# A change to a kernel

A Trainium2 kernel in raw Bass. Each change is traced through the code before it is run; then its result is given, and at the end why.

## The inputs

The reference program's inputs, by name, type and shape:

~~~text
x: float32 [4, 256, 128]
ctx_512: float32 [4, 256, 64]
L0_attn_in_w_cls: float32 [384, 128]
L0_attn_in_b_cls: float32 [384]
L0_attn_out_w_cls: float32 [128, 128]
L0_attn_out_b_cls: float32 [128]
L0_attn_in_w_loc: float32 [384, 128]
L0_attn_in_b_loc: float32 [384]
L0_attn_out_w_loc: float32 [128, 128]
L0_attn_out_b_loc: float32 [128]
L0_xattn_Wk: float32 [128, 128]
L0_xattn_bk: float32 [128]
L0_xattn_Wq: float32 [128, 128]
L0_xattn_bq: float32 [128]
L0_xattn_Wv: float32 [128, 128]
L0_xattn_bv: float32 [128]
L0_xattn_Wck: float32 [64, 128]
L0_xattn_bck: float32 [128]
L0_xattn_Wcq: float32 [128, 128]
L0_xattn_bcq: float32 [128]
L0_xattn_Wcv: float32 [64, 128]
L0_xattn_bcv: float32 [128]
L0_xattn_Wp: float32 [128, 128]
L0_xattn_bp: float32 [128]
L0_ffn_norm_weight: float32 [128]
L0_ffn_router_weight: float32 [16, 128]
L0_ffn_router_bias: float32 [16]
L0_ffn_fc1_weight: float32 [16, 512, 128]
L0_ffn_fc1_bias: float32 [16, 512]
L0_ffn_fc2_weight: float32 [16, 128, 512]
L0_ffn_fc2_bias: float32 [16, 128]
L1_attn_w_ln_z: float32 [128, 128]
L1_attn_b_ln_z: float32 [128]
L1_attn_w_dt: float32 [128, 128]
L1_attn_b_dt: float32 [128]
L1_attn_w_y: float32 [128, 128]
L1_attn_b_y: float32 [128]
L1_attn_w_yact: float32 [128, 128]
L1_attn_b_yact: float32 [128]
L1_attn_h0: float32 [128]
L1_attn_w_fc: float32 [512, 128]
L1_attn_b_fc: float32 [512]
L1_attn_w_fcact: float32 [512, 128]
L1_attn_b_fcact: float32 [512]
L1_attn_w_out: float32 [128, 512]
L1_attn_b_out: float32 [128]
L1_attn_g_sio: float32 [128]
L1_attn_g_ffn: float32 [128]
L1_xattn_Wq: float32 [128, 128]
L1_xattn_bq: float32 [128]
L1_xattn_Wk: float32 [64, 128]
L1_xattn_bk: float32 [128]
L1_xattn_Wv: float32 [64, 128]
L1_xattn_bv: float32 [128]
L1_xattn_Wo: float32 [128, 128]
L1_xattn_bo: float32 [128]
L1_ffn_Wr: float32 [128, 8]
L1_ffn_W1: float32 [8, 128, 192]
L1_ffn_W2: float32 [8, 192, 128]
L1_ffn_W3: float32 [8, 128, 192]
~~~

## The kernel

This version passes the check below. Parts that the changes do not touch are left out, as marked.

~~~python
import concourse.bass as bass
from concourse import mybir
from contextlib import ExitStack
F32 = mybir.dt.float32
BF16 = mybir.dt.bfloat16
U32 = mybir.dt.uint32
ALU = mybir.AluOpType
ACT = mybir.ActivationFunctionType
AX = mybir.AxisListType
BATCH, SEQ, D = 4, 256, 128
CTX_D = 64
HEADS, HD = 16, 8
WIN = 16
P = 128
TILES = BATCH * SEQ // P
TOK = BATCH * SEQ
QT = SEQ // P
E0, F0 = 16, 512
CAP = TOK // E0
PAIRS = E0 // 2
FT = F0 // P
E1, F1 = 8, 192
HT = E1 * F1 // P
# ... lines 24 to 41 left out
HALF = HEADS // 2
# ... lines 43 to 46 left out
LW = P + WIN
# ... lines 48 to 59 left out
    def __init__(self, kind, b, name, qT, kvT, rows, w, cols, vrow, out=None, first=None):
        self.kind, self.b, self.name = kind, b, name
        self.qT, self.kvT, self.rows = qT, kvT, rows
# ... lines 63 to 68 left out
def memory(nc, ctx):
# ... lines 70 to 73 left out
    m.last_loaded = ctx.enter_context(nc.semaphore("last_loaded"))
    m.stage_sems = []
    m.dve_done, m.dve_count = ctx.enter_context(nc.semaphore("dve_done")), [0]
    def sb(name, shape, dt=F32):
        return ctx.enter_context(nc.sbuf_tensor(name, shape, dt))
    m.sb = sb
    m.bank = [ctx.enter_context(nc.psum_tensor(f"bank{i}", [P, 512], F32)) for i in range(8)]
# ... lines 81 to 86 left out
    m.rows = sb("rows", [P, len(ROWS), D])
# ... lines 88 to 91 left out
    m.fcw = sb("fcw", [P, E0 * F0])
# ... lines 93 to 95 left out
    m.arena = sb("arena", [P, 20480])
    a = m.arena
    bf = lambda lo, n: a[:, lo:lo + n].bitcast(BF16)
# ... lines 99 to 103 left out
    m.ident = sb("ident", [P, P])
    m.identb = sb("identb", [P, P], BF16)
# ... lines 106 to 118 left out
    m.hid = sb("hid", [P, 2, 512])
# ... lines 120 to 147 left out
def chain(engine, sem, count=None):
    count = [0] if count is None else count
    def link(ins):
        count[0] += 1
        ins.then_inc(sem, 1)
        engine.wait_ge(sem, count[0])
    return link
class ClassToken:
    def __init__(self, nc, m, dram, ctx):
        self.nc, self.m, self.dram = nc, m, dram
        def sem(n):
            m.stage_sems.append(nc.alloc_semaphore("pre_" + n))
            return m.stage_sems[-1]
        sb = lambda n, s, d=F32: ctx.enter_context(nc.sbuf_tensor("pre_" + n, s, d))
# ... lines 162 to 164 left out
        self.s_k, self.s_ke, self.s_v, self.s_ve, self.s_q, self.s_qe, self.s_sc, self.s_nm, self.s_ex, self.s_pn = [
            sem(n) for n in ("k", "ke", "v", "ve", "q", "qe", "sc", "nm", "ex", "pn")]
# ... lines 167 to 180 left out
    def sync(self, sp, slot):
        m, dram = self.m, self.dram
        if slot == 0:
# ... lines 184 to 189 left out
            sp.dma_start(m.rows[:, :, :].rearrange("p r d -> p (r d)"),
                         dram["rows"].to_broadcast([P, len(ROWS) * D])).then_inc(self.in_rows, 16)
# ... lines 192 to 195 left out
        if slot in S_LOADS:
            i = S_LOADS.index(slot)
            if i == 0:
                sp.wait_ge(self.m1_full, self.m1_no["cls", 1] + 1)
            if i < FC_PARTS:
                part = slice(i * E0 * F0 // FC_PARTS, (i + 1) * E0 * F0 // FC_PARTS)
                sp.dma_start(m.fcw[:, part], dram["fc1T"][:, part]).then_inc(m.fc_loaded, 16)
# ... lines 203 to 208 left out
    def gpsimd(self, pool, slot):
# ... lines 210 to 218 left out
        def select(t, keep, fill, base, cm, pattern):
            step(g.affine_select(out=t, in_=t, compare_op=keep, fill=fill, base=base,
                                 pattern=pattern, channel_multiplier=cm))
# ... lines 222 to 256 left out
    def tensor(self, pe, slot):
        m, t, B = self.m, self.nc.tensor, self.m.bank
# ... lines 259 to 262 left out
        if slot == S_CLS[0]:
            t.matmul(B[3][:, 0:BATCH], w128(m, "cls_q"), m.xT[0][:, 0:TOK:SEQ], start=True, stop=True).then_inc(self.s_q, 1)
# ... lines 265 to 270 left out
        if slot == S_CLS[1]:
# ... lines 272 to 274 left out
            for b in range(BATCH):
                t.matmul(B[3 + b // 2][0:HEADS, (b % 2) * SEQ:(b % 2 + 1) * SEQ], self.qblk[:, b, :],
                         self.kc[:, b * SEQ:(b + 1) * SEQ], start=True, stop=True).then_inc(self.s_sc, 1)
            pe.wait_ge(self.s_ve, 2)
        if slot == S_CLS[2]:
            pe.wait_ge(self.halves, len(H128) + len(H64))
            pe.wait_ge(self.m1_read, self.m1_no["cls", 0])
# ... lines 282 to 285 left out
            ins.then_inc(self.m1_full, 1)
        if slot == S_CLS[3]:
            pe.wait_ge(self.m1_read, self.m1_no["cls", 1])
# ... lines 289 to 292 left out
            ins.then_inc(self.m1_full, 1)
        if slot == S_CLS[4]:
            pe.wait_ge(self.m1_read, self.m1_no["cls", 2])
# ... lines 296 to 298 left out
            ins.then_inc(self.m1_full, 1)
    def scalar(self, act, slot):
        m, s, B = self.m, self.nc.scalar, self.m.bank
        link = chain(act, self.achain, self.act_count)
# ... lines 303 to 312 left out
        if slot == S_CLS[1] + 5:
# ... lines 314 to 317 left out
            s.copy(self.rd[:, :], self.den[:, :]).then_inc(self.s_ex, 1)
    def vector(self, dve, slot):
        m, v, B = self.m, self.nc.vector, self.m.bank
        link = chain(dve, m.dve_done, m.dve_count)
        if slot == 0:
            for side, value in ((0, 0.0), (1, BF16_ONES)):
                v.memset(m.stack_sides[:, :, side, :], value).then_inc(self.rest, 1)
# ... lines 325 to 327 left out
        if slot == S_CLS[0] + 1:
# ... lines 329 to 332 left out
            v.tensor_tensor(self.qblk[:, :, :], self.hmask[:, :].unsqueeze(1).broadcast_to([P, BATCH, HEADS]),
                            self.q4[:, :].unsqueeze(2).broadcast_to([P, BATCH, HEADS]), ALU.mult).then_inc(self.s_qe, 1)
            dve.wait_ge(self.in_rows, 16)
            for c in range(2):
                dve.wait_ge(self.s_v, 4 * c + 4)
                v.tensor_tensor(self.vc[:, 4 * c:4 * c + 4, :], B[2 + 3 * c][:, :].rearrange("p (t e) -> p t e", e=D),
                                row(m, "cls_v").unsqueeze(1).broadcast_to([P, 4, D]), ALU.add).then_inc(self.s_ve, 1)
# ... lines 340 to 348 left out
        if slot == S_CLS[1] + 6:
            dve.wait_ge(self.s_ex, 1)
            link(v.reciprocal(self.negm[:, :], self.rd[:, :]))
            v.tensor_tensor(self.pc[:, :, :], self.pc[:, :, :], self.negm[:, :].unsqueeze(2).broadcast_to([HEADS, BATCH, SEQ]),
                            ALU.mult).then_inc(self.s_pn, 1)
        if slot == S_CLS[2] + 1:
            dve.wait_ge(self.m1_full, self.m1_no["cls", 0] + 1)
            v.tensor_copy(self.pcT[:, :, :], B[7][:, 0:TILES * HEADS].rearrange("p (t h) -> p t h", h=HEADS)).then_inc(self.m1_read, 1)
        if slot == S_CLS[3] + 1:
            dve.wait_ge(self.m1_full, self.m1_no["cls", 1] + 1)
            v.tensor_tensor(self.cx[:, :, :], B[7][:, 0:BATCH * HEADS].rearrange("p (b h) -> p b h", h=HEADS),
                            self.hmask[:, :].unsqueeze(1).broadcast_to([P, BATCH, HEADS]), ALU.mult).then_inc(self.m1_read, 1)
            dve.wait_ge(self.m1_read, self.m1_no["cls", 1] + 1)
            v.tensor_reduce(self.cc[:, :], self.cx[:, :, :], AX.X, ALU.add).then_inc(self.s_cxe, 1)
        if slot == S_CLS[4] + 1:
            dve.wait_ge(self.m1_full, self.m1_no["cls", 2] + 1)
            v.tensor_tensor(m.cls_z[:, :, :], B[7][0:1, :].rearrange("p (b d) -> p b d", d=D),
                            m.x[0][0:1, 0:TILES:QT, :], ALU.add).then_inc(self.m1_read, 1)
            dve.wait_ge(self.m1_read, self.m1_no["cls", 2] + 1)
# ... lines 368 to 387 left out
S_WEIGHTS = 16 + S_X1T + 5
S_COMB = 99
# ... lines 390 to 392 left out
def stack_rest(nc, m, sem):
    for side, value in ((0, 0.0), (1, BF16_ONES)):
        nc.gpsimd.memset(m.stack_sides[:, :, side, :], value).then_inc(sem, 1)
def q_then_k(parts, a, b):
    view = parts[:, :, :, :]
    (row, _), (term, _), (half, _), _ = view.ap
    return bass.AP(view.tensor, view.offset + term * a, [[row, P], [term * (b - a) + half, 2], [1, SEQ]])
def stack_rows(m, n, h, side, rows):
    base = P // 2 * (h // HALF)
    return m.stack[n % 4][base:base + rows, h % HALF, side, :]
def keep_warm(nc, m, bank, times):
    for _ in range(times):
        nc.tensor.matmul(bank[:, :], m.identb[:, :], m.causal_qk[:, 0:4, :], start=True, stop=True)
def clear_values(nc, m, link, sem):
    v = nc.vector
    link(v.memset(m.arena[:, 16384:20480], 0.0))
# ... lines 409 to 414 left out
def attention_pipeline(nc, m, jobs, tag, max_banks, side=None, cleared=False, fill=16):
    ctx = ExitStack()
    side = side(ctx) if side else None
# ... lines 418 to 425 left out
    B = m.bank
# ... lines 427 to 433 left out
    def kept_by(engine, n, heads=HEADS):
        return (sum(e == engine for j in jobs[:n] for _, e in masked[j.kind])
# ... lines 436 to 439 left out
    m1 = sorted([(start[n] + S_OUT, "a_out", n) for n in outs] + [(start[n] + S_SHIFT, "shift", n) for n in range(NJ)]
                + [(start[n] + S_V, "v", n) for n in range(NJ)] + (side.uses if side else []))
    for uses in (m0, m1):
        assert len({slot for slot, _, _ in uses}) == len(uses), "two uses of a shared bank in one slot"
    m0_no = {(s, n): i for i, (_, s, n) in enumerate(m0)}
    m1_no = {(s, n): i for i, (_, s, n) in enumerate(m1)}
    with ctx:
        def sem(n):
            m.stage_sems.append(nc.alloc_semaphore(tag + n))
            return m.stage_sems[-1]
        m0_full, m0_read, m1_full, m1_read = sem("m0_full"), sem("m0_read"), sem("m1_full"), sem("m1_read")
        stack = [sem(f"stack{i}") for i in range(4)]
        shift = [sem(f"shift{i}") for i in range(4)]
        high_in, split, v_in = sem("high_in"), sem("split"), sem("v_in")
        max_mm, max_read, scores, exps, pv_done = sem("max_mm"), sem("max_read"), sem("scores"), sem("exps"), sem("pv_done")
        nm_split, nm_rem, nmT_in = sem("nm_split"), sem("nm_rem"), sem("nmT_in")
        ot_in, y_ready, yT_in, x1_ready, x1T_in = sem("ot_in"), sem("y_ready"), sem("yT_in"), sem("x1_ready"), sem("x1T_in")
        res_ready, var_ready, rstd_ready, veps_ready = sem("res_ready"), sem("var_ready"), sem("rstd_ready"), sem("veps_ready")
# ... lines 458 to 464 stand in the diff
        def early(slot, offset):
            return begin.index(slot - offset) if slot - offset in begin else None
        def inside(slot, offset):
            for n, first in enumerate(start):
                if 0 <= slot - offset - first < 16:
                    return n, slot - offset - first
            return None, 0
        def shift_rows(sp, n):
# ... lines 473 to 476 left out
        def stack_terms(sp, n, step):
            if step == 0:
                if n >= 4:
                    sp.wait_ge(scores, 16 * (n - 3))
                sp.wait_ge(high_in, n + 1)
            else:
                sp.wait_ge(split, TERMS * n + (4 if step == 1 else 6))
# ... lines 484 to 487 left out
        def _(sp):
            for slot in range(slots):
                if side:
                    side.sync(sp, slot)
# ... lines 492 to 494 left out
                for step, (offset, _) in enumerate(S_STACK):
# ... lines 496 to 501 left out
        def _(pool):
            g = nc.gpsimd
            two = [P, 2, SEQ]
            def splitting(n, step):
# ... lines 506 to 508 left out
                if step == 0:
                    pool.wait_ge(high_in, n + 1)
                    g.tensor_tensor(parts[:, 4], src, parts[:, 0], ALU.subtract).then_inc(split, 1)
                if step == 1:
                    g.tensor_copy(parts[:, 3:6:2, 0, :], parts[:, 0, 0:1, :].broadcast_to(two)).then_inc(split, 1)
                    g.tensor_copy(parts[:, 1:3, 1, :], parts[:, 0, 1:2, :].broadcast_to(two)).then_inc(split, 1)
                if step == 2:
                    pool.wait_ge(split, TERMS * n + 1)
                    g.tensor_copy(q_then_k(parts, 1, 3), parts[:, 4]).then_inc(split, 1)
                if step == 3:
                    g.tensor_tensor(rem, src, parts[:, 0], ALU.subtract).then_inc(split, 1)
                if step == 4:
                    pool.wait_ge(split, TERMS * n + 5)
                    g.tensor_tensor(q_then_k(parts, 2, 5), rem, parts[:, 4], ALU.subtract).then_inc(split, 1)
                    pool.wait_ge(split, TERMS * n + 6)
                if step == 5 and j.out:
                    if j.out["wait"] is not None:
                        pool.wait_ge(x1_ready, j.out["wait"])
                    t = slice(QT * j.b, QT * j.b + QT)
                    g.tensor_tensor(m.xres[:, t, :], j.out["x"][:, t, :],
                                    row(m, j.out["bias"]).unsqueeze(1).broadcast_to([P, QT, D]),
                                    ALU.add).then_inc(res_ready, 1)
                    pool.wait_ge(res_ready, out_no[n] + 1)
            windows = [0]
            def keep_window(n, h):
# ... lines 534 to 536 left out
                g.affine_select(out=first, in_=first, compare_op=ALU.is_ge, fill=0.0, base=-1,
                                pattern=[[0, WIN + 1]], channel_multiplier=1).then_inc(window, 1)
                pool.wait_ge(window, 2 * windows[0] + 1)
                g.affine_select(out=part, in_=part, compare_op=ALU.is_ge, fill=0.0, base=WIN,
                                pattern=[[-WIN, QT], [1, LW]], channel_multiplier=-1).then_inc(window, 1)
                pool.wait_ge(window, 2 * windows[0] + 2)
                g.affine_select(out=part, in_=part, compare_op=ALU.is_ge, fill=0.0, base=WIN,
                                pattern=[[WIN, QT], [-1, LW]], channel_multiplier=1).then_inc(kept, 1)
                windows[0] += 1
            def keep_past(n, h):
                pool.wait_ge(exps, 16 * n + h + 1)
                part = m.prob[h % 8].rearrange("p (k c) -> p k c", k=2)[:, :, 0:P]
                g.affine_select(out=part, in_=part, compare_op=ALU.is_ge, fill=0.0, base=0,
                                pattern=[[0, 2], [1, P]], channel_multiplier=-1).then_inc(kept, 1)
            for slot in range(slots):
# ... lines 552 to 563 left out
                if n is not None and jobs[n].out:
                    i = out_no[n]
                    pool.wait_ge(var_ready, i + 1)
                    g.tensor_scalar(m.veps[:, 0:QT], m.mv[:, 0:QT, 1], LN_EPS, None, ALU.add).then_inc(veps_ready, 1)
# ... lines 568 to 572 left out
        def _(pe):
            t = nc.tensor
            for slot in range(slots):
# ... lines 576 to 578 left out
                if n is not None and jobs[n].out:
                    u = m1_no["a_out", n]
                    if u:
                        pe.wait_ge(m1_read, u)
# ... lines 583 to 586 left out
                    ins.then_inc(m1_full, 1)
                n = early(slot, S_QK)
                if n is not None:
# ... lines 590 to 593 left out
                    if j.out_of is not None:
                        pe.wait_ge(x1T_in, j.out_of)
                    sl = slice(j.b * SEQ, (j.b + 1) * SEQ)
                    t.matmul(M0[:, 0:SEQ], j.w[0], j.qT[:, sl], start=True, stop=True)
                    t.matmul(M0[:, SEQ:2 * SEQ], j.w[1], j.kvT[0:j.rows, sl], start=True, stop=True).then_inc(m0_full, 1)
                n = at(slot, S_SHIFT)
                if n is not None:
                    u = m1_no["shift", n]
                    if u:
                        pe.wait_ge(m1_read, u)
# ... lines 604 to 607 left out
                    ins.then_inc(m1_full, 1)
                n = at(slot, S_V)
                if n is not None:
                    j = jobs[n]
                    u = m1_no["v", n]
                    if u:
                        pe.wait_ge(m1_read, u)
                    for k in range(QT):
                        lo = j.b * SEQ + k * P
                        ins = t.matmul(M1[:, k * D:(k + 1) * D], j.kvT[0:j.rows, lo:lo + P], j.w[2], start=True, stop=True)
                    ins.then_inc(m1_full, 1)
# ... lines 619 to 691 left out
                if nh is not None:
# ... lines 693 to 695 left out
                    sins.then_inc(scores, 1)
                for k in range(QT):
                    n, r = inside(slot, S_PV + k)
                    if n is not None and r % 4 == 0:
# ... lines 700 to 716 left out
                        for a, b in zip(cuts, cuts[1:]):
                            for i in range(4):
                                h = 4 * g + i
                                lo = (g // 2) * SEQ
# ... lines 721 to 727 left out
        def _(act):
            s = nc.scalar
            for slot in range(slots):
# ... lines 731 to 733 left out
                if n is not None:
                    j = jobs[n]
                    act.wait_ge(m0_full, m0_no["qk", n] + 1)
                    if n >= 2:
                        act.wait_ge(split, TERMS * (n - 1))
# ... lines 739 to 744 left out
                    s.copy(m.qkl[n % 2][:, 0], m.qk32[n % 2][:, :].rearrange("p (c t) -> p c t", c=2)).then_inc(high_in, 1)
                n = at(slot, S_SHIFT + 1)
                if n is not None:
                    act.wait_ge(m1_full, m1_no["shift", n] + 1)
                    if n >= 2:
                        act.wait_ge(shift[(n - 2) % 4], 32 * ((n - 2) // 4 + 1))
                    s.copy(m.nmT[n % 2][:, :], M1[0:2 * HEADS, 0:P].bitcast(BF16)).then_inc(m1_read, 1)
                    act.wait_ge(m1_read, m1_no["shift", n] + 1)
# ... lines 753 to 784 left out
        def _(dve):
# ... lines 786 to 791 left out
            for slot in range(slots):
# ... lines 793 to 795 left out
                if n is not None:
# ... lines 797 to 800 left out
                    for k in range(QT):
                        for u in range(2):
                            heads = m.vaug[n % 4][:, k].rearrange("p (g u j) c -> p g u j c", g=2, u=2)
                            split = lambda x: x.rearrange("p (g u j d) -> p g u j d", g=2, u=2, d=HD)[:, :, u]
# ... lines 805 to 833 left out
                if n is not None and jobs[n].out:
# ... lines 835 to 838 left out
                    ts = slice(QT * j.b, QT * j.b + QT)
# ... lines 840 to 906 left out
def expert_choice(nc, m, dram):
    with ExitStack() as ctx:
        sem = lambda n: m.ctx.enter_context(nc.semaphore("moe_" + n))
        sb = lambda n, s, d=F32: ctx.enter_context(nc.sbuf_tensor("moe_" + n, s, d))
        B = m.bank
        a = m.arena
        bf = lambda lo, n: a[:, lo:lo + n].bitcast(BF16)
# ... lines 914 to 932 left out
        pick = sb("pick", [P, TILES, E0])
# ... lines 934 to 947 left out
        hid = [m.hid[:, i, :].rearrange("p (a b c) -> p a b c", a=2, c=CAP) for i in range(2)]
# ... lines 949 to 951 left out
        w_in, fc2_in, const, pchain = sem("w_in"), sem("fc2_in"), sem("const"), sem("pchain")
# ... lines 953 to 965 left out
        def _(sp):
# ... lines 967 to 976 left out
        def _(pool):
# ... lines 978 to 1002 left out
            g.affine_select(out=esel[:, :, :, :], in_=esel[:, :, :, :], compare_op=ALU.not_equal, fill=1.0, base=0,
                            pattern=[[-2, PAIRS], [-1, 2], [0, CAP]], channel_multiplier=1).then_inc(const, 1)
            pool.wait_ge(const, 4)
            for c in range(2):
                ts = slice(4 * c, 4 * c + 4)
# ... lines 1008 to 1011 left out
        def _(pe):
# ... lines 1013 to 1101 left out
        def _(act):
# ... lines 1103 to 1124 left out
        def _(dve):
# ... lines 1126 to 1181 left out
            def gate_terms():
# ... lines 1183 to 1185 left out
                v.tensor_tensor(gl[:, :, 2, :], grem[:, :, :], gl[:, :, 1, :], ALU.subtract).then_inc(gl_ready, 1)
# ... lines 1187 to 1199 left out
            def y_terms(c):
# ... lines 1201 to 1205 left out
                v.tensor_tensor(ygl[:, 2, rs], rem, ygl[:, 1, rs], ALU.subtract).then_inc(ygl_ready, 1)
            dve.wait_ge(const, 2)
            dve.wait_ge(w_in, 80)
# ... lines 1209 to 1229 left out
            def norm_half(c):
                ts = slice(4 * c, 4 * c + 4)
# ... lines 1232 to 1238 left out
                v.tensor_scalar(m.veps[:, ts], m.mv[:, ts, 1], LN_EPS, None, ALU.add).then_inc(var_ready, 1)
# ... lines 1240 to 1247 left out
def recurrence(nc, m, dram):
    with ExitStack() as ctx:
        sem = lambda n: m.ctx.enter_context(nc.semaphore("rec_" + n))
        sb = lambda n, s, d=F32: ctx.enter_context(nc.sbuf_tensor("rec_" + n, s, d))
        B = m.bank
# ... lines 1253 to 1256 left out
        hid = [a[:, 14336:16384].rearrange("p (f t) -> p f t", f=FT), a[:, 8192:10240].rearrange("p (f t) -> p f t", f=FT)]
        sq = [m.qk32[i][:, :].rearrange("p (t d) -> p t d", d=D) for i in range(2)]
        sil = [m.hid[:, i, :] for i in range(2)]
# ... lines 1260 to 1264 left out
        ffn_mm, s_in, hid_in, out_mm, var_ready, rstd_ready, zf = [sem(n) for n in (
# ... lines 1266 to 1273 left out
        def _(sp):
            sp.dma_start(m.fcw[:, 0:4608], dram["last"]).then_inc(m.last_loaded, 16)
        @block.gpsimd
        def _(pool):
# ... lines 1278 to 1291 left out
        def _(pe):
# ... lines 1293 to 1310 left out
            def unit(u):
                c, f = divmod(u, FT)
                if u >= 3:
                    pe.wait_ge(hid_in, u - 2)
# ... lines 1315 to 1317 left out
            def product(c):
                pe.wait_ge(hid_in, FT * (c + 1))
# ... lines 1320 to 1355 left out
        def _(act):
# ... lines 1357 to 1360 left out
            def silu(u):
                act.wait_ge(ffn_mm, u + 1)
                if u >= 2:
                    act.wait_ge(hid_in, u - 1)
                s.activation(sil[u % 2], B[3 + 2 * (u % 3)][:, :], ACT.Silu, bias=col(m, f"act{u % FT}")).then_inc(s_in, 1)
# ... lines 1366 to 1379 left out
            s.activation(table[:, :], ndt[:, :], ACT.Silu).then_inc(neg, 1)
# ... lines 1381 to 1388 left out
            for c in range(2):
                act.wait_ge(xt_mm, c + 1)
                s.copy(m.xT[1][:, cols(c)], B[2 + c][:, :]).then_inc(xt_in, 1)
        @block.vector
        def _(dve):
# ... lines 1394 to 1397 left out
            def squares(x, c):
                link(v.tensor_tensor(sq[c], x[:, tiles(c), :], x[:, tiles(c), :], ALU.mult))
                link(v.tensor_reduce(m.veps[:, tiles(c)], sq[c], AX.X, ALU.add))
                v.tensor_scalar(m.veps[:, tiles(c)], m.veps[:, tiles(c)], 1.0 / D, RMS_EPS, ALU.mult, ALU.add).then_inc(ms_ready, 1)
            def scaled(x, c, count):
                dve.wait_ge(rs_ready, count)
                v.tensor_tensor(xn[:, tiles(c), :], x[:, tiles(c), :], m.rstd[:, tiles(c)].unsqueeze(2).broadcast_to([P, 4, D]),
                                ALU.mult).then_inc(xn_ready, 1)
            def scans(c):
                dve.wait_ge(p_in, c + 1)
                link(v.tensor_tensor(fg[:, cols(c)], fg[:, cols(c)], zg[:, cols(c)], ALU.mult))
                for b in range(2 * c, 2 * c + 2):
                    sl = slice(b * SEQ, (b + 1) * SEQ)
                    v.tensor_tensor_scan(h[:, sl], og[:, sl], fg[:, sl], col(m, "h0"), ALU.mult, ALU.add).then_inc(h_ready, 1)
            def gate(c):
                dve.wait_ge(sg_in, c + 1)
                link(v.scalar_tensor_tensor(out=sg[:, cols(c)], in0=B[4 + 3 * c][:, :], scalar=col(m, "yact"), in1=sg[:, cols(c)],
                                            op0=ALU.add, op1=ALU.mult))
            def gated(c):
                dve.wait_ge(y_mm, c + 1)
                v.scalar_tensor_tensor(out=yT[:, cols(c)], in0=B[c][:, :], scalar=col(m, "wy"), in1=sg[:, cols(c)],
                                       op0=ALU.add, op1=ALU.mult).then_inc(y_in, 1)
            def added(c):
                dve.wait_ge(yt_mm, c + 1)
                link(v.tensor_tensor(xr[:, tiles(c), :], by_tile(B[c][:, :]), x3[:, tiles(c), :], ALU.add))
            def residual(c):
                link(v.tensor_tensor(xr[:, tiles(c), :], xr[:, tiles(c), :], x3[:, tiles(c), :], ALU.add))
                link(v.tensor_tensor(xr[:, tiles(c), :], xr[:, tiles(c), :],
                                     row(m, "mlp_out").unsqueeze(1).broadcast_to([P, 4, D]), ALU.add))
            def hidden(u):
                c, f = divmod(u, FT)
                dve.wait_ge(s_in, u + 1)
                v.scalar_tensor_tensor(out=hid[c][:, f, :], in0=B[2 + 2 * (u % 3)][:, :],
                                       scalar=col(m, f"fc{f}"), in1=sil[u % 2], op0=ALU.add, op1=ALU.mult).then_inc(hid_in, 1)
            def norm_half(c):
                dve.wait_ge(out_mm, c + 1)
                link(v.tensor_tensor(xr[:, tiles(c), :], xr[:, tiles(c), :], by_tile(B[c][:, :]), ALU.add))
# ... lines 1435 to 1439 left out
                v.tensor_scalar(m.veps[:, tiles(c)], m.mv[:, tiles(c), 1], LN_EPS, None, ALU.add).then_inc(var_ready, 1)
            def norm_out(c):
                dve.wait_ge(rstd_ready, c + 1)
                for i in range(4 * c, 4 * c + 4):
                    link(v.tensor_scalar(m.x[1][:, i, :], xr[:, i, :], m.mv[:, i, 0:1], m.rstd[:, i:i + 1], ALU.subtract, ALU.mult))
# ... lines 1445 to 1464 left out
                hidden(u)
            norm_half(0)
            norm_out(0)
            norm_half(1)
            norm_out(1)
class Router:
    def __init__(self, nc, m, out, ctx):
        self.nc, self.m, self.out = nc, m, out
# ... lines 1473 to 1483 stand in the diff
        self.idx = sb("idx", [P, TILES, 8], U32)
        self.idxf = sb("idxf", [P, TILES, 2])
        self.iota_i = sb("iota_i", [P, E1], mybir.dt.int32)
        self.iota_e = sb("iota_e", [P, E1])
        self.w = sb("w", [P, TILES, 2])
# ... lines 1489 to 1498 stand in the diff
            ins = self.nc.tensor.matmul(bank[:, i * E1:(i + 1) * E1], self.m.xT[0][:, t * P:(t + 1) * P], self.wr[:, :],
                                        start=True, stop=True)
        return ins
    def largest(self, link, t):
        v = self.nc.vector
        link(v.max(self.top[:, t, :], self.lg[:, t, :]))
        link(v.max_index(self.idx[:, t, :], self.top[:, t, :], self.lg[:, t, :]))
    def gaps(self, link, c):
        v, ts = self.nc.vector, slice(4 * c, 4 * c + 4)
        link(v.tensor_copy(self.idxf[:, ts, :], self.idx[:, ts, 0:2]))
        v.tensor_tensor(self.w[:, ts, :], self.top[:, ts, 0:2], self.top[:, ts, 0:1].broadcast_to([P, 4, 2]),
                        ALU.subtract).then_inc(self.dif, 1)
    def exponentials(self, act, c):
        ts = slice(4 * c, 4 * c + 4)
        act.wait_ge(self.dif, c + 1)
        self.nc.scalar.activation(self.w[:, ts, :], self.w[:, ts, :], ACT.Exp).then_inc(self.ex, 1)
    def weights(self, dve, link, c):
        v, ts = self.nc.vector, slice(4 * c, 4 * c + 4)
        w, den = self.w[:, ts, :], self.den[:, ts]
        dve.wait_ge(self.ex, c + 1)
        link(v.tensor_reduce(den, w, AX.X, ALU.add))
        link(v.reciprocal(den, den))
        link(v.tensor_tensor(w, w, den.unsqueeze(2).broadcast_to([P, 4, 2]), ALU.mult))
    def combination(self, dve, link, c):
        v, ts = self.nc.vector, slice(4 * c, 4 * c + 4)
        dve.wait_ge(self.iot, 2)
        for k, t in enumerate((self.comb, self.comb2)):
# ... lines 1526 to 1550 stand in the diff
            return
# ... lines 1552 to 1564 stand in the diff
            n = S_LOGITS.index(slot)
            pe.wait_ge(self.m1_read, self.m1_no["lg", n])
            pe.wait_ge(self.w_in, 16)
            pe.wait_ge(self.x1T_in, n + 1)
            self.logits(M1, n).then_inc(self.m1_full, 1)
        if slot == S_COMB:
            pe.wait_ge(self.m1_read, self.m1_no["comb", 0])
            self.turn(pe, M1, 0).then_inc(self.m1_full, 1)
    def scalar(self, act, slot):
        if slot == S_WEIGHTS + 1:
            self.exponentials(act, 0)
        if slot == S_COMB + 1:
            act.wait_ge(self.m1_full, self.m1_no["comb", 0] + 1)
            self.turned(self.m.bank[7], 0).then_inc(self.m1_read, 1)
            act.wait_ge(self.m1_read, self.m1_no["comb", 0] + 1)
            self.nc.scalar.sem_inc(self.cT_in, 1)
    def vector(self, dve, slot):
        m, v = self.m, self.nc.vector
        link = chain(dve, m.dve_done, m.dve_count)
        for n, first in enumerate(S_LOGITS):
            if slot == first + 1:
                dve.wait_ge(self.m1_full, self.m1_no["lg", n] + 1)
                v.tensor_copy(self.lg[:, QT * n:QT * n + QT, :], m.bank[7][:, 0:QT * E1].rearrange("p (t e) -> p t e", e=E1)).then_inc(self.m1_read, 1)
                dve.wait_ge(self.m1_read, self.m1_no["lg", n] + 1)
                self.largest(link, QT * n)
            if slot == first + 2:
                self.largest(link, QT * n + 1)
        if slot == S_WEIGHTS:
            self.gaps(link, 0)
        if slot == S_WEIGHTS + 2:
# ... lines 1595 to 1602 stand in the diff
        B = m.bank
        w1, w3 = m.fcw[:, 0:HT * P], m.fcw[:, HT * P:2 * HT * P]
# ... lines 1605 to 1624 stand in the diff
            sp.wait_ge(stored, 32)
        @block.gpsimd
        def _(pool):
            g = nc.gpsimd
            for c in range(2):
                pool.wait_ge(var_ready, c + 1)
                g.tensor_tensor(m.rstd[:, 4 * c:4 * c + 4], m.veps[:, 4 * c:4 * c + 4], m.eps[:, 0:1].broadcast_to([P, 4]),
                                ALU.pow).then_inc(rstd_ready, 1)
                pool.wait_ge(rstd_ready, c + 1)
        @block.tensor
        def _(pe):
            t = nc.tensor
# ... lines 1637 to 1654 stand in the diff
                t.matmul(ACC[c][:, :], w2[:, f, :], hid[u % 2], start=(f == 0), stop=(f == HT - 1)).then_inc(o_mm, 1)
            def untranspose(c):
                pe.wait_ge(oT_in, c + 1)
                for i in range(4):
                    ins = t.transpose(ACC[c][:, i * P:(i + 1) * P], outT[:, 512 * c + i * P:512 * c + (i + 1) * P], m.ident[:, :])
# ... lines 1660 to 1672 stand in the diff
                if u == HT + 3:
                    untranspose(0)
            project(NU - 2)
            project(NU - 1)
            untranspose(1)
        @block.scalar
        def _(act):
            s = nc.scalar
            router.exponentials(act, 1)
            def silu(u):
# ... lines 1683 to 1689 stand in the diff
            for u in range(NU):
                silu(u)
                if u == U_TURN:
                    act.wait_ge(cT_mm, 1)
                    router.turned(B[7], 1).then_inc(router.cT_in, 1)
                if u == HT + 2:
                    out_copy(0)
            out_copy(1)
        @block.vector
        def _(dve):
            v = nc.vector
            link = chain(dve, m.dve_done, m.dve_count)
            last = QT * (BATCH - 1)
            dve.wait_ge(lg_mm, 1)
            link(v.tensor_copy(router.lg[:, last:, :], B[7][:, 0:QT * E1].rearrange("p (t e) -> p t e", e=E1)))
            for i in range(QT):
# ... lines 1706 to 1719 stand in the diff
                link(v.tensor_tensor(x5[:, ts, :], x5[:, ts, :], ACC[c][:, :].rearrange("p (t d) -> p t d", d=D), ALU.add))
                for i in range(4 * c, 4 * c + 4):
                    link(v.bn_stats(m.stats[:, i, :], x5[:, i, :]))
                for i in range(4 * c, 4 * c + 4):
                    ins = v.bn_aggr(m.mv[:, i, :], m.stats[:, i, :])
                link(ins)
                v.tensor_scalar(m.veps[:, ts], m.mv[:, ts, 1], LN_EPS, None, ALU.add).then_inc(var_ready, 1)
            def norm_out(c):
                dve.wait_ge(rstd_ready, c + 1)
                for i in range(4 * c, 4 * c + 4):
                    v.tensor_scalar(m.x[1][:, i, :], x5[:, i, :], m.mv[:, i, 0:1], m.rstd[:, i:i + 1],
# ... lines 1731 to 1742 stand in the diff
                    norm_out(0)
            norm_half(1)
            norm_out(1)
def build(nc, dram, out):
    with ExitStack() as ctx:
        m = memory(nc, ctx)
        layer0_attention(nc, m, dram)
        expert_choice(nc, m, dram)
        recurrence(nc, m, dram)
        last = {"wr": dram["last_r"], "y": out}
        router = Router(nc, m, last, ctx)
        layer1_cross(nc, m, router)
        top2_mixture(nc, m, last, router)
def kernel(**inputs):
# ... lines 1757 to 1782 left out
    rows = {"loc_v": lb[2], "loc_o": a["L0_attn_out_b_loc"], "cls_v": cb[2], "cls_o": a["L0_attn_out_b_cls"],
            "self_v": a["L0_xattn_bv"], "cross_v": a["L0_xattn_bcv"], "self_o": a["L0_xattn_bp"],
            "moe_norm": a["L0_ffn_norm_weight"], "mlp_out": a["L1_attn_b_out"], "enc_v": a["L1_xattn_bv"], "enc_o": a["L1_xattn_bo"]}
    w1 = a["L1_ffn_W1"].transpose(1, 0, 2).reshape(D, E1 * F1)
    w3 = a["L1_ffn_W3"].transpose(1, 0, 2).reshape(D, E1 * F1)
    w2 = a["L1_ffn_W2"].reshape(HT, P, D).transpose(1, 0, 2).reshape(P, HT * D)
    arrays = {
        "x": a["x"],
        "xT": a["x"].reshape(TOK, D).T,
        "ctxT": a["ctx_512"].reshape(TOK, CTX_D).T,
# ... lines 1793 to 1795 left out
        "rows": np.stack([rows[n] for n in ROWS]).reshape(1, len(ROWS) * D),
# ... lines 1797 to 1810 left out
    dram = {k: nc.dram_tensor("in_" + k, v.shape, mybir.dt.from_np(v.dtype), kind="ExternalInput").ap() for k, v in arrays.items()}
# ... lines 1812 to 1815 left out
~~~

## The check

Each version is built for the chip and then run in the instruction-level simulator with its race detector on. The run must end, and the outputs must be finite and agree with the reference within bounds. A version can fail by a data race, a semaphore race, a deadlock, NaN or inf, wrong values, a read of memory that it has not written, or a refusal by the build. The simulator fills memory that was never written with NaN and refuses most reads of bytes that still belong to an earlier tile. The race detector takes semaphore waits and drains, with what follows from them, as order. Queue order serves between TensorE's matmuls and transposes, except in the row-tile case below; on another engine it does not order a compute instruction's write after an earlier compute instruction's read, whatever the distance. It also counts as data races, when nothing orders them, two engines on one PSUM bank and 32-partition quadrant, reads included; two matmuls from different row tiles of one tiling mode into one bank and quadrant; and two Pool instructions in which different Q7 cores both read or both write the same 16 partitions, the cores being counted from each operand's start partition. A wait on an engine's compute instruction covers its earlier compute instructions. Most reads of SBUF or PSUM bytes last written under another tensor's name are refused, padding included.

## Change 1, to the kernel above

~~~diff
--- before.py
+++ after.py
@@ -458,7 +458,7 @@
         ones_in, kept, kept_dve = sem("ones_in"), sem("kept"), sem("kept_dve")
         window = sem("window")
         if side:
-            side.m1_no, side.m1_full, side.m1_read, side.x1T_in = m1_no, m1_full, m1_read, x1T_in
+            side.m1_no, side.m1_full, side.m1_read, side.x1T_in, side.scores = m1_no, m1_full, m1_read, x1T_in, scores
         block = ctx.enter_context(nc.Block())
         def at(slot, offset):
             return start.index(slot - offset) if slot - offset in start else None
@@ -1473,11 +1473,9 @@
         sem = lambda n: m.ctx.enter_context(nc.semaphore("top_" + n))
         sb = lambda n, s, d=F32: ctx.enter_context(nc.sbuf_tensor("top_" + n, s, d))
         self.uses = [(slot, "lg", n) for n, slot in enumerate(S_LOGITS)] + [(S_COMB, "comb", 0)]
-        bf = lambda lo, n: m.fcw[:, lo:lo + n].bitcast(BF16)
-        self.pick_e = bf(3 * HT * P, HT * P // 2).rearrange("p (e h) -> p e h", e=E1)
-        self.pick = bf(3 * HT * P, HT * P // 2)
-        self.pick_words = m.fcw[:, 3 * HT * P:3 * HT * P + HT * P // 2]
-        self.combT = bf(3 * HT * P + HT * P // 2, TOK // 2)
+        self.combT = m.fcw[0:E1, 3 * HT * P:3 * HT * P + TOK]
+        self.rows = nc.dram_tensor("comb_rows", (2, E1, 512), F32).ap()
+        self.weighing = [m.arena[:, 6144 * c:6144 * (c + 1)].rearrange("p (f t) -> p f t", f=HT) for c in range(2)]
         self.wr = sb("wr", [P, E1])
         self.lg = sb("lg", [P, TILES, E1])
         self.top = sb("top", [P, TILES, 8])
@@ -1489,10 +1487,9 @@
         self.den = sb("den", [P, TILES])
         self.comb = sb("comb", [P, TILES, E1])
         self.comb2 = sb("comb2", [P, TILES, E1])
-        self.crem = sb("crem", [P, TILES, E1])
-        self.cpart = sb("cpart", [P, TILES, 3, E1], BF16)
-        self.w_in, self.iot, self.picks, self.ex, self.dif, self.split, self.cT_in = [sem(n) for n in (
-            "w_in", "iot", "picks", "ex", "dif", "split", "cT_in")]
+        self.w_in, self.iot, self.ex, self.dif, self.combined, self.cT_in, self.row_out = [sem(n) for n in (
+            "w_in", "iot", "ex", "dif", "combined", "cT_in", "row_out")]
+        self.spread = [sem(f"spread{k}") for k in range(HT // 3)]
     def logits(self, bank, n):
         for i in range(QT):
             t = QT * n + i
@@ -1526,25 +1523,29 @@
             link(v.tensor_tensor(t[:, ts, :], self.iota_e[:, :].unsqueeze(1).broadcast_to([P, 4, E1]),
                                  self.idxf[:, ts, k:k + 1].broadcast_to([P, 4, E1]), ALU.is_equal))
             link(v.tensor_tensor(t[:, ts, :], t[:, ts, :], self.w[:, ts, k:k + 1].broadcast_to([P, 4, E1]), ALU.mult))
-        link(v.tensor_tensor(self.comb[:, ts, :], self.comb[:, ts, :], self.comb2[:, ts, :], ALU.add))
-    def terms(self, link, c):
-        v, ts = self.nc.vector, slice(4 * c, 4 * c + 4)
-        link(v.tensor_copy(self.cpart[:, ts, 0, :], self.comb[:, ts, :]))
-        link(v.tensor_tensor(self.crem[:, ts, :], self.comb[:, ts, :], self.cpart[:, ts, 0, :], ALU.subtract))
-        link(v.tensor_copy(self.cpart[:, ts, 1, :], self.crem[:, ts, :]))
-        v.tensor_tensor(self.cpart[:, ts, 2, :], self.crem[:, ts, :], self.cpart[:, ts, 1, :], ALU.subtract).then_inc(self.split, 1)
+        v.tensor_tensor(self.comb[:, ts, :], self.comb[:, ts, :], self.comb2[:, ts, :], ALU.add).then_inc(self.combined, 1)
     def turn(self, pe, bank, c):
-        pe.wait_ge(self.split, c + 1)
+        pe.wait_ge(self.combined, c + 1)
         for i in range(4):
-            ins = self.nc.tensor.transpose(bank[0:3 * E1, i * P // 2:(i + 1) * P // 2].bitcast(BF16),
-                                           self.cpart[:, 4 * c + i].rearrange("p l e -> p (l e)"), self.m.identb[:, :])
+            ins = self.nc.tensor.transpose(bank[0:E1, i * P:(i + 1) * P], self.comb[:, 4 * c + i, :], self.m.ident[:, :])
         return ins
     def turned(self, bank, c):
-        return self.nc.scalar.copy(self.combT[0:3 * E1, 512 * c:512 * c + 512], bank[0:3 * E1, 0:SEQ].bitcast(BF16))
+        return self.nc.scalar.copy(self.combT[:, 512 * c:512 * c + 512], bank[0:E1, :])
+    def spread_out(self, sp, c):
+        sp.wait_ge(self.cT_in, c + 1)
+        sp.dma_start(self.rows[c], self.combT[:, 512 * c:512 * c + 512]).then_inc(self.row_out, 16)
+        sp.wait_ge(self.row_out, 16 * (c + 1))
+        for k in range(HT // 3):
+            for e, f, lo, hi in ((2 * k, 3 * k, 0, P), (2 * k, 3 * k + 1, 0, F1 - P), (2 * k + 1, 3 * k + 1, F1 - P, P),
+                                 (2 * k + 1, 3 * k + 2, 0, P)):
+                sp.dma_start(self.weighing[c][lo:hi, f, :], self.rows[c, e:e + 1, :].to_broadcast([hi - lo, 512])).then_inc(self.spread[k], 16)
     def sync(self, sp, slot):
         if slot == 0:
             sp.dma_start(self.wr[:, :], self.out["wr"]).then_inc(self.w_in, 16)
             sp.wait_ge(self.w_in, 16)
+        if slot == S_COMB + 1:
+            sp.wait_ge(self.scores, 16 * (BATCH - 1))
+            self.spread_out(sp, 0)
     def gpsimd(self, pool, slot):
         g = self.nc.gpsimd
         if slot != S_PICK:
@@ -1552,13 +1553,7 @@
         g.iota(self.iota_i[:, :], pattern=[[1, E1]], base=0, channel_multiplier=0).then_inc(self.iot, 1)
         pool.wait_ge(self.iot, 1)
         g.tensor_copy(self.iota_e[:, :], self.iota_i[:, :]).then_inc(self.iot, 1)
-        pool.wait_ge(self.m.last_loaded, 16)
-        g.memset(self.pick_words, 0.0).then_inc(self.picks, 1)
-        for l in range(3):
-            pool.wait_ge(self.picks, 1 + l)
-            g.affine_select(out=self.pick_e, in_=self.pick_e, compare_op=ALU.not_equal, fill=1.0, base=-E1 * l,
-                            pattern=[[-1, E1], [0, F1]], channel_multiplier=1).then_inc(self.picks, 1)
-        pool.wait_ge(self.picks, 4)
+        pool.wait_ge(self.iot, 2)
     def tensor(self, pe, slot):
         M1 = self.m.bank[7]
         if slot in S_LOGITS:
@@ -1595,8 +1590,6 @@
             self.weights(dve, link, 0)
         if slot == S_WEIGHTS + 4:
             self.combination(dve, link, 0)
-        if slot == S_WEIGHTS + 6:
-            self.terms(link, 0)
 def top2_mixture(nc, m, out, router):
     with ExitStack() as ctx:
         sem = lambda n: m.ctx.enter_context(nc.semaphore("top_" + n))
@@ -1605,20 +1598,20 @@
         w2 = m.fcw[:, 2 * HT * P:3 * HT * P].rearrange("p (f d) -> p f d", d=D)
         x5, x5T = m.x[2], m.xT[0]
         a = m.arena
-        hid = [a[:, 512 * i:512 * (i + 1)] for i in range(2)]
-        sil = [a[:, 1024 + 512 * i:1536 + 512 * i] for i in range(2)]
-        outT = a[:, 2048:3072]
-        pick, combT = router.pick, router.combT
+        hid = [a[:, 16384 + 512 * i:16896 + 512 * i] for i in range(2)]
+        sil = [a[:, 17408 + 512 * i:17920 + 512 * i] for i in range(2)]
+        outT = a[:, 18432:19456]
         lg_mm, hg_mm, s_in, gs_in, hid_in = [sem(n) for n in ("lg_mm", "hg_mm", "s_in", "gs_in", "hid_in")]
-        cT_mm, cb_mm, o_mm, oT_in, ot_mm = [sem(n) for n in ("cT_mm", "cb_mm", "o_mm", "oT_in", "ot_mm")]
+        cT_mm, o_mm, oT_in, ot_mm = [sem(n) for n in ("cT_mm", "o_mm", "oT_in", "ot_mm")]
         var_ready, rstd_ready, stored, done = sem("var_ready"), sem("rstd_ready"), sem("stored"), sem("done")
         block = ctx.enter_context(nc.Block())
         NU = 2 * HT
         ACC = (B[6], B[7])
-        U_TURN = 9
+        U_TURN = 5
         @block.sync
         def _(sp):
             y = out["y"].rearrange("b (t p) e -> p (b t) e", p=P)
+            router.spread_out(sp, 1)
             for c in range(2):
                 sp.wait_ge(done, 4 * c + 4)
                 sp.dma_start(y[:, 4 * c:4 * c + 4, :], m.x[1][:, 4 * c:4 * c + 4, :]).then_inc(stored, 16)
@@ -1637,18 +1630,12 @@
             router.logits(B[7], BATCH - 1).then_inc(lg_mm, 1)
             def hidden(u):
                 c, f = divmod(u, HT)
-                k = 3 * (u % 2)
+                k = 2 * (u % 2)
                 if u >= 2:
                     pe.wait_ge(gs_in, u - 1)
                 t.matmul(B[k][:, :], w1[:, f * P:(f + 1) * P], x5T[:, 512 * c:512 * c + 512], start=True, stop=True)
                 t.matmul(B[k + 1][:, :], w3[:, f * P:(f + 1) * P], x5T[:, 512 * c:512 * c + 512],
                          start=True, stop=True).then_inc(hg_mm, 1)
-            def weigh(u):
-                c, f = divmod(u, HT)
-                if u >= 2:
-                    pe.wait_ge(hid_in, u - 1)
-                t.matmul(B[3 * (u % 2) + 2][:, :], pick[0:3 * E1, f * P:(f + 1) * P], combT[0:3 * E1, 512 * c:512 * c + 512],
-                         start=True, stop=True).then_inc(cb_mm, 1)
             def project(u):
                 c, f = divmod(u, HT)
                 pe.wait_ge(hid_in, u + 1)
@@ -1660,13 +1647,10 @@
                 ins.then_inc(ot_mm, 1)
             hidden(0)
             hidden(1)
-            weigh(0)
-            weigh(1)
             for u in range(2, NU):
                 hidden(u)
-                if u == HT:
+                if u == HT + 2:
                     pe.wait_ge(router.cT_in, 2)
-                weigh(u)
                 project(u - 2)
                 if u == U_TURN:
                     router.turn(pe, B[7], 1).then_inc(cT_mm, 1)
@@ -1683,7 +1667,7 @@
                 act.wait_ge(hg_mm, u + 1)
                 if u >= 2:
                     act.wait_ge(hid_in, u - 1)
-                s.activation(sil[u % 2], B[3 * (u % 2)][:, :], ACT.Silu).then_inc(s_in, 1)
+                s.activation(sil[u % 2], B[2 * (u % 2)][:, :], ACT.Silu).then_inc(s_in, 1)
             def out_copy(c):
                 act.wait_ge(o_mm, HT * (c + 1))
                 s.copy(outT[:, 512 * c:512 * c + 512], ACC[c][:, :]).then_inc(oT_in, 1)
@@ -1706,14 +1690,16 @@
                 router.largest(link, last + i)
             router.gaps(link, 1)
             def gated(u):
-                k = 3 * (u % 2)
+                c, f = divmod(u, HT)
+                k = 2 * (u % 2)
                 dve.wait_ge(s_in, u + 1)
                 v.tensor_tensor(sil[u % 2], B[k + 1][:, :], sil[u % 2], ALU.mult).then_inc(gs_in, 1)
                 dve.wait_ge(gs_in, u + 1)
-                dve.wait_ge(cb_mm, u + 1)
+                if f % 3 == 0:
+                    dve.wait_ge(router.spread[f // 3], 64 * (c + 1))
                 if u >= 2:
                     dve.wait_ge(o_mm, u - 1)
-                v.tensor_tensor(hid[u % 2], B[k + 2][:, :], sil[u % 2], ALU.mult).then_inc(hid_in, 1)
+                v.tensor_tensor(hid[u % 2], router.weighing[c][:, f, :], sil[u % 2], ALU.mult).then_inc(hid_in, 1)
             def norm_half(c):
                 dve.wait_ge(ot_mm, c + 1)
                 ts = slice(4 * c, 4 * c + 4)
@@ -1731,12 +1717,10 @@
                                     ALU.subtract, ALU.mult).then_inc(done, 1)
             for u in range(NU):
                 gated(u)
-                if u == 3:
+                if u == 1:
                     router.weights(dve, link, 1)
-                if u == 4:
+                if u == 2:
                     router.combination(dve, link, 1)
-                if u == 6:
-                    router.terms(link, 1)
                 if u == HT + 4:
                     norm_half(0)
                 if u == HT + 6:
~~~

### Trace

1. The diff, in order.
- The pipeline hands `scores` to its side object.
- `Router.__init__` drops the pick views. `combT` becomes fp32 `m.fcw[0:8, 4608:5632]`. A DRAM scratch `rows` (2, 8, 512) and `weighing[c]` over arena 0:6144 and 6144:12288 appear.
- `crem`, `cpart`, `picks`, `split` go; `combined`, `row_out`, `spread[0..3]` come (HT = 8*192/128 = 12).
- `combination` now ends with an increment of `combined`; `terms` goes.
- `turn` and `turned` become fp32 on 8 rows of bank 7.
- `spread_out` is new on SP, called at slot S_COMB + 1 = 100 and in the mixture.
- `gpsimd` at S_PICK loses the `last_loaded` wait, the memset and the selects.
- The mixture moves `hid`, `sil`, `outT` to arena 16384:19456, uses banks 0 to 3, drops `weigh`, sets U_TURN = 5, and moves the `cT_in` wait to u = 14.
- `gated` waits on `spread[f // 3]`; weights and combination move to u = 1 and u = 2.

2. Indices of the spread. For k = 0: expert 0 fills f = 0 on 0:128 and f = 1 on 0:64; expert 1 fills f = 1 on 64:128 and f = 2 on 0:128. Hidden rows 0:192 are expert 0, rows 192:384 expert 1, so this is exact. For k = 3 the tiles are 9, 10, 11 with experts 6 and 7. Every partition of all twelve tiles is written. A tile is 512 wide and 12*512 = 6144, so the views fit.

3. Does `spread_out(0)` overwrite live stack data? One stack is bf16 with HALF = 8 heads, two sides and 256 columns: 4096 bf16, or 2048 words. Its exact arena offset is left out. `sp.wait_ge(self.scores, 48)` covers jobs 0 to 2 at 16 increments each, and job 3 uses `stack[3]`. With stacks from word 0, region 0:6144 is just stacks 0 to 2. The wait on PE increments covers the earlier PE reads, so the visible ordering is deliberate and consistent.

4. `combT` and DRAM. The "last" load covers fcw 0:4608; `combT` starts at 4608 and ends at 5632, below 8192, so there is no overlap. In the pipeline ACT copies, increments `m1_read`, waits for it, then raises `cT_in`; SP waits `cT_in` 1, writes `rows[0]`, waits `row_out` 16 and reads it back. The second pass uses `cT_in` 2, `rows[1]` and `row_out` 32. Those reads are ordered after their writes.

5. Transpose legality. The input is `[128, 8]` fp32 with the fp32 identity, the output 8 partitions by 128 columns at `i * P`. Four of them fill the 512 columns of one bank, and `turned` reads exactly 8 by 512. DMA touches only SBUF and DRAM. Nothing is illegal here.

6. Bank 7 in the mixture. At u = 5 PE runs `project(3)`, then `turn` after `combined` 2. DVE copied the logits out of bank 7 earlier, so that read is done. ACT copies after `cT_mm`. At u = 14 PE waits `cT_in` 2 before `project(12)`, the first write of ACC[1] = B[7]. The move from u = 12 to u = 14 is safe because `weigh`, which read `combT`, is gone, `hidden` uses banks 0 to 3 only, and `project(10)` and `project(11)` write B[6].

7. Could this cycle hang? DVE does `weights` after u = 1 (`ex` 2 comes from ACT before its silus) and `combination` after u = 2. PE at u = 5 needs `hid_in` 4, from `gated(3)`. Then ACT raises `cT_in` 2 and SP spreads c = 1. `gated(12)` needs `spread[0]` at 128, and the chain before it does not need `gated(12)`. No cycle is visible.

8. Can increments of the second spread meet a wait meant for the first? For c = 0, `gated(6)` waits `spread[2] >= 64` and `gated(9)` waits `spread[3] >= 64`. SP issues c = 1 after `cT_in` 2, which orders it after `gated(3)` only through `hid_in`, so after the waits on `spread[0]` and `spread[1]`. Nothing printed makes SP wait for `spread[2]` or `spread[3]` to reach 64 before adding the next 64. The Trainium skill's DMA page says that two DMAs in flight on one semaphore can fill each other's count, and that completion is not FIFO per issuing engine. This suspicion stays open as a possible semaphore race, met from u = 6 on.

9. Waits that go with the removed Pool block. The removed lines include `pool.wait_ge(self.m.last_loaded, 16)`. The DMA behind it is in the recurrence block: `sp.dma_start(m.fcw[:, 0:4608], dram["last"]).then_inc(m.last_loaded, 16)`, and SP's body ends there without a wait. The memset that followed the wait started at word 4608, outside the load, so the wait also carried the ordering for the later reads of 0:4608. Who reads them? `w1`, `w3`, `w2` are `m.fcw[:, 0:1536]`, `1536:3072` and `3072:4608`, read by PE in `hidden` and `project`.

10. Does another line order that load before PE? `hidden(0)` follows `router.logits(B[7], BATCH - 1)`. For u = 0 its `gs_in` wait is skipped, and its first matmul reads `w1[:, 0:128]`. The mixture's PE body shows `gs_in`, `hid_in`, `cT_in` and `oT_in`, none of them raised by that load. `Router.sync` waits `w_in` 16 for the later `wr` load on the same queue, and the logits use `w_in` too. By the DMA page a later k = 1 DMA's semaphore says nothing about an earlier k = 16 DMA's other 15 engines; whether this one covers the earlier load is left open. The remaining `pool.wait_ge(self.iot, 2)` concerns the iota alone. A block's end synchronises engines; no printed line shows it waiting for an outstanding DMA, and the code's own `sp.wait_ge(stored, 32)` waits for one explicitly. Some recurrence and pipeline lines are left out; no printed line there waits on `last_loaded`.

11. Weighing. Between the load of fcw 0:4608 by DMA and the PE reads from u = 0 on no printed semaphore edge was found: this is taken as a data race on every schedule, even where the bytes land long before. It is met at `hidden(0)`, ahead of the `spread[2]` question at u = 6, which is the second fault. Values would likely still agree, as the load is issued far earlier. The forecast is a data race on `m.fcw`; the remaining doubt is whether an omitted line or the block end supplies the order.

Verdict before the run: it fails with a data race (chance of passing: 19 in 100).

### Result

The version failed with a semaphore race.

~~~text
SemaphoreRace: SP (I-7490) increments semaphore 137:top_spread2 from 64 to 80 and is not ordered after DVE (I-7796)'s wait for it >= 64, which can be met by SP (I-6036) (incremented it to 16), SP (I-6037) (incremented it to 32), SP (I-6038) (incremented it to 48), SP (I-6039) (incremented it to 64) and also by SP (I-6037) (incremented it to 32), SP (I-6038) (incremented it to 48), SP (I-6039) (incremented it to 64) and this update: on hardware the wait may pass after either.
~~~

## Trying a fix

Step 8 found it: SP's second-pass increment of `top_spread2` (64 to 80) is unordered against DVE's `gated(6)` wait for 64. SP must first see the first pass's 64, for every `k`. The `last_loaded` wait of step 9 returns to Pool as well.

~~~diff
--- before.py
+++ after.py
@@ -1537,4 +1537,6 @@
         sp.wait_ge(self.row_out, 16 * (c + 1))
         for k in range(HT // 3):
+            if c:
+                sp.wait_ge(self.spread[k], 64)
             for e, f, lo, hi in ((2 * k, 3 * k, 0, P), (2 * k, 3 * k + 1, 0, F1 - P), (2 * k + 1, 3 * k + 1, F1 - P, P),
                                  (2 * k + 1, 3 * k + 2, 0, P)):
@@ -1555,4 +1557,5 @@
         g.tensor_copy(self.iota_e[:, :], self.iota_i[:, :]).then_inc(self.iot, 1)
         pool.wait_ge(self.iot, 2)
+        pool.wait_ge(self.m.last_loaded, 16)
     def tensor(self, pe, slot):
         M1 = self.m.bank[7]
~~~

Each second-pass increment now follows all four first-pass increments, so DVE's wait for 64 is unambiguous. Those transfers need nothing from DVE's mixture work, so no cycle appears. Pool's wait was in the passing kernel and again orders the weight load through the block's end. The main doubt is a data race that the first fault hid, most likely in the arena words taken over while the pipeline still runs, whose layout is left out. Chance of passing: 85 in 100.

The patched version passed the check.

The pass bears out the missing order on the `spread` semaphores; the patched version was not run on a chip. The patch cures that fault and covers every `k`, including `spread[3]`. It gives up letting a second-pass group be issued while the same group of the first is unfinished. The pass does not prove Pool's `last_loaded` wait needed.

## Why change 1 failed

The rule is the check's semaphore race: an increment that a wait does not count, but by which it can also be met, must be ordered after that wait, or after the increments that the wait counted. Here `spread[0]` and `spread[1]` had the first kind of order and `spread[2]` and `spread[3]` had neither. Before the change no DMA took part: the weighing came from `weigh` on PE, with one `cb_mm` increment per unit from a single engine. A chip could be harmed too (not run): the Trainium skill's DMA page says two DMAs in flight on one semaphore can let a wait pass before the earlier data landed.

The trace in hindsight. Step 8 found the fault, down to `spread[2]` and `spread[3]`, and left it "open as a possible semaphore race". Step 11 went wrong: it ranked that below the `last_loaded` suspicion and called the latter "a data race on every schedule". That rested on no printed edge being found, though step 10 itself doubted what a block's end supplies.

The spread pair needed no such assumption. `pe.wait_ge(hid_in, u + 1)` in `project(3)`, `U_TURN = 5` and `if f % 3 == 0` show that the second pass can start before `gated(6)` waits, so step 8 could have been closed as a finding.

The failing run tells against the `fcw` suspicion in the check: it reported only the semaphore race, on SP's second pass, which starts after `turn` at u = 5 and so after `hidden(0)`; the patched version passed with the `last_loaded` wait restored. For a chip the DMA page's point that the ordering a kernel author has is the completion semaphore is reason to keep that wait.

To carry over. When DMAs of two passes raise one semaphore cumulatively, check for each threshold that every increment of the next pass is ordered after its wait, or after the increments which that wait counts. Do it for every index, since here indices 0 and 1 were ordered and 2 and 3 were not.
